# A change to a kernel

A Trainium2 kernel in raw Bass. Each change is traced through the code before it is run; then its result is given, and at the end why.

## The inputs

From the reference program:

~~~python
kernel_name = 'mk_gnn_preln_d4_gnn_r16_9cd523'
~~~

The reference program's inputs, by name, type and shape:

~~~text
x: float32 [625, 512]
src: int32 [20000]
dst: int32 [20000]
edge_weight: float32 [20000]
node_vec1: float32 [625, 1]
L0_gnn_W_conv: float32 [512, 128]
L0_gnn_b_conv: float32 [128]
L0_gnn_W_lin: float32 [128, 512]
L0_gnn_b_lin: float32 [512]
L1_gnn_W_l: float32 [512, 512]
L1_gnn_W_r: float32 [512, 512]
L1_gnn_b: float32 [512]
L2_gnn_f_w1: float32 [64, 16]
L2_gnn_f_b1: float32 [16]
L2_gnn_f_w2: float32 [16, 16]
L2_gnn_f_b2: float32 [16]
L2_gnn_s1_w: float32 [4, 16, 512]
L2_gnn_s1_b: float32 [4, 512]
L2_gnn_b1_w: float32 [4, 16, 512]
L2_gnn_b1_b: float32 [4, 512]
L2_gnn_wq: float32 [4, 512, 512]
L2_gnn_bq: float32 [4, 512]
L2_gnn_wk: float32 [4, 512, 512]
L2_gnn_bk: float32 [4, 512]
L2_gnn_wv: float32 [4, 512, 512]
L2_gnn_bv: float32 [4, 512]
L2_gnn_wo: float32 [4, 512, 512]
L2_gnn_bo: float32 [4, 512]
L2_gnn_s2_w: float32 [4, 16, 512]
L2_gnn_s2_b: float32 [4, 512]
L2_gnn_b2_w: float32 [4, 16, 512]
L2_gnn_b2_b: float32 [4, 512]
L2_gnn_m_w1: float32 [4, 512, 512]
L2_gnn_m_b1: float32 [4, 512]
L2_gnn_m_w2: float32 [4, 512, 512]
L2_gnn_m_b2: float32 [4, 512]
L3_gnn_W_f: float32 [512, 4, 64]
L3_gnn_att_src_f: float32 [4, 64]
L3_gnn_att_dst_f: float32 [4, 64]
L3_gnn_bias_f: float32 [256]
L3_gnn_W_b: float32 [512, 4, 64]
L3_gnn_att_src_b: float32 [4, 64]
L3_gnn_att_dst_b: float32 [4, 64]
L3_gnn_bias_b: float32 [256]
L3_gnn_W_fuse: float32 [512, 512]
L3_gnn_b_fuse: float32 [512]
L3_gnn_bn_gamma: float32 [512]
L3_gnn_bn_beta: float32 [512]
~~~

## The kernel

This version passes the check below. Parts that the changes do not touch are left out, as marked.

~~~python
from contextlib import ExitStack
import numpy as np
import concourse.bass as bass
from concourse import mybir
F32 = mybir.dt.float32
F32R = mybir.dt.float32r
BF16 = mybir.dt.bfloat16
F16 = mybir.dt.float16
I32 = mybir.dt.int32
ALU = mybir.AluOpType
ACT = mybir.ActivationFunctionType
AX = mybir.AxisListType
P = 128
N = 625
NT = (N + P - 1) // P
NP = NT * P
TAIL = N - (NT - 1) * P
HALF = NP // 2
D = 512
KT = D // P
E = 20000
GROUP = 512
CH = GROUP // P
NG = (E + GROUP - 1) // GROUP
ELAST = E - (NG - 1) * GROUP
WIN = 40
PASS_MUL = 2 ** 16 // WIN + 1
assert all((i * PASS_MUL) >> 16 == i // WIN for i in range(NP + 1))
HOT = 4
assert NG % HOT == 0 and NT * 2 * WIN <= 512
ACCW = NP + WIN
BLOCKS = 4
HEADS = 4
DH = D // HEADS
L3H = 4
L3C = D // (2 * L3H)
NJ = 2 * L3H
NF = 32
C16 = 16
EPS = 1e-5
NOEDGE = -1e30
RING = 6
STAGE = 2
LAG = 3
NBIG, NROW = 3, 2
PRE_BIG = ["src", "w", "base", "dst"] + [f"l0_{t}" for t in range(NT)] + ["z1", "cond", "hall"]
MID_BIG = ["degw", "degc", "agg"] + [f"l1_{t}" for t in range(NT)]
def norm_order(ln):
    return [f"c{ln}_0", f"c{ln}_1", f"t{ln}_0", f"c{ln}_2", f"t{ln}_1", f"c{ln}_3", f"t{ln}_2",
            f"c{ln}_4", f"t{ln}_3", f"t{ln}_4"]
def values_among(norm, at):
    steps = []
    for n in norm:
        steps += [f"v{t}" for t in range(NT) if at[t] == n] + [n]
    return steps + [f"v{t}" for t in range(NT) if at[t] is None]
def attention_order(scores_first):
    steps = []
    for k in range(HEADS * NT + LAG):
        scores = [("S", k)] if k < HEADS * NT else []
        kk = k - LAG
        turned = [("PV", kk // NT - 1)] if kk >= NT and kk % NT == 0 else []
        turned += [("T", kk)] if kk >= 0 else []
        steps += scores + turned if scores_first else turned + scores
    return steps + [("PV", HEADS - 1)]
ATT = attention_order(True)
ATT_ACT = attention_order(False)
V_MADE = ("c0_3", "c0_4", "t0_4", None, None)
V_READ = ("t0_3", "t0_4", None, None, None)
BLOCK_BIG = (norm_order(0) + [f"q{h}" for h in range(HEADS)] + [f"k{h}" for h in range(HEADS)]
             + [f"{a}{b}" for a, b in ATT] + norm_order(1) + [f"m{o}" for o in range(KT)])
L3_BIG = ([f"l3_{t}" for t in range(NT)] + [f"mt{t}" for t in range(NT)] + ["as"]
          + [f"am{j}" for j in range(NJ)] + ["vt"]
          + ["vb0"] + sum([[f"vb{j + 1}", f"va{j}"] if j < NJ - 1 else [f"va{j}"] for j in range(NJ)], [])
          + ["rec"] + [f"rb{k}" for k in range(KT)] + [f"f{o}" for o in range(KT)])
PRE_ROW = ["vec", "brow"] + [f"o{t}" for t in range(NT)]
MID_ROW = [f"z{t}" for t in range(NT)] + sum([[f"r{t}", f"a{t}"] for t in range(NT)], [])
ROW_SPARE = -3 * NT % NROW
BLOCK_ROW = [f"v{t}" for t in range(NT)] + [f"spare{i}" for i in range(ROW_SPARE)] + [f"wo{t}" for t in range(NT)] + [f"m2_{t}" for t in range(NT)]
L3_ROW = [f"H{t}" for t in range(NT)] + sum([[f"P{j}a", f"P{j}b"] for j in range(NJ)], []) + [f"y{t}" for t in range(NT)]
ROW_SPLIT = (3 * P, NP - 3 * P)
NE = 4
assert PRE_BIG.index("hall") == len(PRE_BIG) - 1 and PRE_BIG.index("hall") % NBIG == 2
BIG_SPARE = -len(BLOCK_BIG) % NBIG
# ... lines 84 to 86 left out
BIGB = len(BIG0)
BIGBLK = {n: BIGB + i for i, n in enumerate(BLOCK_BIG)}
BIG3 = {n: BIGB + BLOCKS * len(BLOCK_BIG) + i for i, n in enumerate(L3_BIG)}
ROW0 = {n: i for i, n in enumerate(PRE_ROW + MID_ROW)}
ROWB = len(ROW0)
ROWBLK = {n: ROWB + i for i, n in enumerate(BLOCK_ROW)}
ROW3 = {n: ROWB + BLOCKS * len(BLOCK_ROW) + i for i, n in enumerate(L3_ROW)}
Q_CONV, Q_LIN, Q_L, Q_R = 0, 1, 2, 2 + KT
RING_BLK = 2 + 2 * KT
PERBLK = 6 * KT
F_LOADS = 3 + 2 * 4
VECS = 3 * BLOCKS * KT + 4 * KT + 1
RING_L3 = RING_BLK + BLOCKS * PERBLK
S_COND = RING_BLK
S_BLK = S_COND + 4
S_PERBLK = PERBLK + 4
S_L3 = S_BLK + BLOCKS * S_PERBLK
assert PERBLK % RING == 0 and S_PERBLK % STAGE == 0
WV, WQ, WK, WO, W1, W2 = (KT * i for i in range(6))
LN_L1, LN_IN, LN_BLK = NT, 2 * NT, 3 * NT
LN_L3 = LN_BLK + NT + BLOCKS * 2 * NT
XN_L3 = LN_BLK
def wide(ap640):
    return ap640.rearrange("p (h n) -> p h n", h=2)
def build(nc, a, out):
    ctx = ExitStack()
    with ctx:
        def sb(name, shape, dt):
            return ctx.enter_context(nc.sbuf_tensor(name, shape, dt))
        def sem(name):
            return ctx.enter_context(nc.semaphore(name))
# ... lines 118 to 206 left out
        psum = ctx.enter_context(nc.psum_tensor("psum", [P, 2 * NBIG + NROW, D], F32))
# ... lines 208 to 210 left out
        def bwide(u):
            return big[u % NBIG][:, :, 0:HALF]
        def bflat(u):
            return big[u % NBIG][:, :, :].rearrange("p h n -> p (h n)")[:, 0:NP]
        def scat(b):
            return big[b // 2][:, b % 2, 0:NT * 2 * WIN]
        def brow(u):
            return row[u % NROW][:, :]
        big_full = sem("big_full")
        big_read = sem("big_read")
        row_full = sem("row_full")
# ... lines 222 to 314 left out
        def ld_count(n):
            dmas = {S_COND + i: 6 for i in range(4)}
            for b in range(BLOCKS):
                dmas |= {S_BLK + b * S_PERBLK + PERBLK + i: 6 for i in range(4)}
            return sum(16 * dmas.get(i, 1) for i in range(n % STAGE, n + 1, STAGE))
        LD_PERBLK = ld_count(S_BLK + S_PERBLK) - ld_count(S_BLK)
        def ringpart(m):
            return ringw[:, m % RING, 0, :], ringw[:, m % RING, 1, :]
        def wait_apart(eng, semaphore, value):
            eng.wait_ge(semaphore, value)
            if not isinstance(value, int):
                eng.nop(nofuse=True)
        block = ctx.enter_context(nc.Block())
        def item_used(eng, n):
            j, st = divmod(n, NT)
            if st < NT - 1:
                eng.wait_ge(p_used, j * (NT - 1) + st + 1)
            else:
                eng.wait_ge(row_full, ROW3[f"P{j}b"] + 1)
        def pool_l3(g, rstd_of, rest):
            def item(i):
                rest(S_L3 + i, ringpart(RING_L3 + i))
            item(2)
            for t in range(NT):
                rstd_of(LN_L3 + t, t)
            item(3)
            g.wait_ge(row_full, ROWB + BLOCKS * len(BLOCK_ROW))
            for t in range(NT):
                g.tensor_scalar(mask[:, t, :], mask[:, t, :], DH ** -0.5, flag[:, 3, t:t + 1], ALU.mult, ALU.add).then_inc(m3_up, 1)
            g.memset(Hx[:, :, :, L3C:2 * L3C], 1.0).then_inc(one_up, 1)
            for i in range(KT):
                item(KT + i)
            for n in range(NJ * NT):
                j, st = divmod(n, NT)
                if st < NT - 1:
                    g.wait_ge(e_up, j * (NT - 1) + st + 1)
                else:
                    g.wait_ge(big_read, BIG3[f"va{j}"] + 1)
                m = mask[:, st, :] if j < L3H else maskT[:, st, :]
                g.tensor_tensor(ebuf[n % NE], ebuf[n % NE], m, ALU.add).then_inc(em_up, 1)
            for o in range(KT):
                g.wait_ge(bn_up, 3 * o + 3)
                g.tensor_scalar(bnc[:, 0, o:o + 1], mv3[:, o, 1:2], EPS, 1.0, ALU.add, ALU.mult).then_inc(bn_eps_up, 1)
                g.wait_ge(bn_eps_up, o + 1)
                g.tensor_tensor(bnc[:, 1, o:o + 1], bnc[:, 0, o:o + 1], half[:, 0:1], ALU.pow).then_inc(bn_rstd_up, 1)
        def act_l3(act, high, turned_relu):
            def item(i):
                high(S_L3 + i, ringpart(RING_L3 + i)[0])
            act.wait_ge(row_read, ROWB + BLOCKS * len(BLOCK_ROW))
            for i, n in enumerate(("L3_gnn_att_src_", "L3_gnn_att_dst_")):
                for d in range(2):
                    act.dma_start(bias[:, i, d * L3H * L3C:(d + 1) * L3H * L3C],
                                  a[n + "fb"[d]].rearrange("h c -> (h c)").partition_broadcast(P)).then_inc(bias_ld, 16)
            act.activation(l3pick, ident[0:2 * NJ, 0:2 * NJ], ACT.Copy).then_inc(l3hi_up, 1)
            act.activation(l3pair.rearrange("p (j c) -> p j c", j=NJ), ident[0:NJ, 0:NJ].unsqueeze(2).broadcast_to([NJ, NJ, L3C]),
                           ACT.Copy).then_inc(l3hi_up, 1)
            for t in range(NT):
                if t < 4:
                    item(2 + t)
                turned_relu(BIG3[f"l3_{t}"], 0, t)
            for t in range(NT):
                act.wait_ge(row_full, ROW3[f"H{t}"] + 1)
                act.activation(Hx[:, t, :, :].rearrange("p k (s c) -> p k s c", s=3)[:, :, 0:3:2, :],
                               brow(ROW3[f"H{t}"]).rearrange("p (k s c) -> p k s c", k=NJ // 2, s=2), ACT.Copy).then_inc(hx_up, 1)
            act.wait_ge(big_read, BIG3["mt0"])
            for t in range(NT):
                act.wait_ge(big_full, BIG3[f"mt{t}"] + 1)
                act.activation(maskT[:, t, :], bflat(BIG3[f"mt{t}"]), ACT.Copy).then_inc(big_read, 1)
            item(6)
            item(7)
            def rows_high(name, rows):
                act.wait_ge(big_full, BIG3[name] + 1)
                act.activation(l3rows[0:rows, 0, :], bflat(BIG3[name])[0:rows, :], ACT.Copy).then_inc(l3hi_up, 1)
            def sums(j):
                mine, other = (j % 2) * L3C, (1 - j % 2) * L3C
                act.wait_ge(row_full, ROW3[f"P{j}b"] + 1)
                if j >= 2:
                    act.wait_ge(den_full, j - 1)
                for h in range(2):
                    act.activation(den_row[h][other:other + 1], brow(ROW3[f"P{j}{'ab'[h]}"])[other:other + 1, 0:ROW_SPLIT[h]], ACT.Copy).then_inc(den_up, 1)
                for h in range(2):
                    act.activation(comb[mine:mine + L3C, j // 2, h * ROW_SPLIT[0]:h * ROW_SPLIT[0] + ROW_SPLIT[h]],
                                   brow(ROW3[f"P{j}{'ab'[h]}"])[mine:mine + L3C, 0:ROW_SPLIT[h]], ACT.Copy).then_inc(row_read, 1)
            rows_high("as", NJ)
            rows_high("vt", 2 * NJ)
            act.wait_ge(as_up, 2)
            def comb_high(k):
                act.wait_ge(big_read, BIG3[f"rb{k}"] + 1)
                act.activation(combT[:, 0, k, :], comb[:, k, :], ACT.Identity, bias=l3col[:, 0, k:k + 1]).then_inc(comb_hi_up, 1)
            for n in range(NJ * NT):
                j, st = divmod(n, NT)
                act.wait_ge(em_up, n + 1)
                act.activation(ebuf[n % NE], ebuf[n % NE], ACT.Exp, bias=l3s[:, 4, st, j:j + 1]).then_inc(p_up, 1)
                if st == 0 and j:
                    sums(j - 1)
            sums(NJ - 1)
            rows_high("rec", NJ)
            for k in range(KT):
                comb_high(k)
            for o in range(KT):
                act.wait_ge(sh_up, 3 * o + 3)
                act.activation(fT[:, o, :], fT[:, o, :], ACT.Relu, bias=bnc[:, 3, o:o + 1], scale=bnc[:, 2, o:o + 1]).then_inc(fn_up, 1)
        def pe_l3(pe, turn_norm):
# ... lines 418 to 420 left out
            for t in range(NT):
# ... lines 422 to 425 left out
                for d in range(2):
                    def weight(k):
                        return [r[:, (k % 2) * w:(k % 2 + 1) * w] for r in ringpart(RING_L3 + 2 * d + k // 2)]
                    ins = row_mm(pe, brow(u)[:, d * w:(d + 1) * w], sum([parts(tile_of(yT, k, t), weight(k)) for k in range(KT)], []))
                ins.then_inc(row_full, 1)
            pe.wait_ge(m3_up, NT)
            for t in range(NT):
# ... lines 433 to 444 left out
            def spread(u, i, n):
                free_big(pe, u)
                pick = l3pick[0:n, i:i + 1].broadcast_to([n, P])
                wide_mm(pe, u, [(pick, l3rows[0:n, part, :]) for part in range(2)]).then_inc(big_full, 1)
# ... lines 449 to 458 left out
            def den_turn(j):
                at = (1 - j % 2) * L3C
                pe.wait_ge(den_up, 2 * j + 2)
                pe.wait_ge(row_read, ROW3[f"P{j}b"] + 1)
                for t in range(NT):
                    h, c = (0, t * P) if t < 3 else (1, t * P - ROW_SPLIT[0])
                    ins = pe.matmul(den_col[:, t * NJ + j:t * NJ + j + 1], den_row[h][at:at + 1, c:c + P], ident[at:at + 1, at:at + 1],
                                    start=True, stop=True, skip_group_check=True)
                ins.then_inc(den_full, 1)
# ... lines 468 to 470 left out
            for n in range(NJ * NT):
# ... lines 472 to 482 left out
                for h in range(2):
                    lo = h * ROW_SPLIT[0]
                    ins = pe.matmul(brow(ROW3[f"P{j}{'ab'[h]}"])[:, 0:ROW_SPLIT[h]], lhs, ebuf[n % NE][:, lo:lo + ROW_SPLIT[h]],
                                    start=(st == 0), stop=(st == NT - 1))
                ins.then_inc(*((p_used, 1) if st < NT - 1 else (row_full, 2)))
            den_turn(NJ - 1)
            u = BIG3["rec"]
# ... lines 490 to 506 left out
            for t in range(NT):
                u = ROW3[f"y{t}"]
                free_row(pe, u)
                for o in range(KT):
                    ins = pe.transpose(brow(u)[:, o * P:(o + 1) * P], fT[:, o, t * P:(t + 1) * P], ident[:, :])
                ins.then_inc(row_full, 1)
        def dve_l3(dve, tile_stats, relu_norm, step):
            f32 = lambda ap: ap.bitcast(F32)
# ... lines 515 to 530 left out
            dve.wait_ge(att_up, 2 * NT)
            dve.tensor_scalar(l3s[:, 3, :, :], l3s[:, 0, :, :], 0.8, None, ALU.mult).then_inc(as_up, 1)
            dve.tensor_scalar(l3s[:, 4, :, :], l3s[:, 0, :, :], 0.2, None, ALU.mult).then_inc(as_up, 1)
            def rows_rest(name, rows, nth):
                u = BIG3[name]
                dve.wait_ge(big_read, u)
                dve.wait_ge(l3hi_up, nth)
                dve.tensor_tensor(l3rows[0:rows, 1, :], bflat(u)[0:rows, :], f32(l3rows[0:rows, 0, :]), ALU.subtract).then_inc(big_read, 1)
# ... lines 539 to 558 left out
            def comb_rest(k):
                dve.wait_ge(comb_hi_up, k + 1)
                dve.scalar_tensor_tensor(combT[:, 1, k, :], comb[:, k, :], l3col[:, 0, k:k + 1], f32(combT[:, 0, k, :]),
                                         ALU.add, ALU.subtract).then_inc(comb_lo_up, 1)
            def second_branch(j):
                u = BIG3[f"vb{j}"]
                dve.wait_ge(big_full, u + 1)
                if j >= 2:
                    dve.wait_ge(big_read, BIG3[f"va{j - 2}"] + 1)
                dve.tensor_copy(wide(vbrow[j % 2]), bwide(u)).then_inc(big_read, 1)
# ... lines 569 to 582 left out
            sums = l3s[:, 2, :, :].rearrange("p t j -> p (t j)")
            dve.tensor_scalar(sums, den_col, 1e-16, None, ALU.add).then_inc(rec_up, 1)
            dve.wait_ge(rec_up, 1)
            dve.reciprocal(sums, sums).then_inc(rec_up, 1)
# ... lines 587 to 595 left out
            for o in range(KT):
                u = BIG3[f"f{o}"]
                dve.wait_ge(big_full, u + 1)
                dve.tensor_scalar(wide(fT[:, o, :]), bwide(u), l3col[:, 1, o:o + 1], None, ALU.add).then_inc(big_read, 1)
                dve.wait_ge(big_read, u + 1)
                for i, (lo, hi) in enumerate(((0, HALF), (HALF, N))):
# ... lines 602 to 611 left out
            for t in range(NT):
                u = ROW3[f"y{t}"]
                dve.wait_ge(row_full, u + 1)
                dve.tensor_tensor(x[:, t, :], x[:, t, :], brow(u), ALU.add).then_inc(row_read, 1)
        def finish(sp):
            for t in range(NT):
                sp.wait_ge(row_read, ROW3[f"y{t}"] + 1)
                rows = TAIL if t == NT - 1 else P
                sp.dma_start(out[t * P:t * P + rows, :], x[0:rows, t, :]).then_inc(stored, 16)
            sp.wait_ge(stored, 16 * NT)
        @block.sync
        def _(sp):
# ... lines 624 to 635 left out
            def stage(n, src, it=0):
                if n >= STAGE:
                    sp.wait_ge(split_done, n - STAGE + 1 + it * S_PERBLK)
                to = raw[:, n % STAGE, :]
                if len(src.shape) == 3:
                    to = to.rearrange("p (k c) -> p k c", k=src.shape[1])
                sp.dma_start(to, src).then_inc(raw_ld[n % STAGE], 16)
            def stage_cond(n, w, b, extra, it=0):
                sp.wait_ge(split_done, n - STAGE + 1 + it * S_PERBLK)
                for i in range(4):
                    sp.dma_start(raw[32 * i:32 * i + C16, n % STAGE, :], w).then_inc(raw_ld[n % STAGE], 16)
                sp.dma_start(raw[C16:P:32, n % STAGE, :], b.unsqueeze(0).broadcast_to([4, D])).then_inc(raw_ld[n % STAGE], 16)
                c = extra.shape[1]
                sp.dma_start(raw[C16 + 1:P:32, n % STAGE, :].rearrange("p (k c) -> p k c", c=c),
                             extra[0:4, :].unsqueeze(1).broadcast_to([4, D // c, c])).then_inc(raw_ld[n % STAGE], 16)
            def columns(w, h):
                return w[:, h * P:(h + 1) * P].rearrange("(k p) c -> p k c", p=P)
# ... lines 653 to 683 left out
                stage_cond(S_L3 - 4 + i, w[BLOCKS - 1], b[BLOCKS - 1], extra)
            for i, w in enumerate((a["L3_gnn_W_f"], a["L3_gnn_W_b"])):
                for j in range(2):
                    stage(S_L3 + 2 * i + j, w[2 * j * P:2 * (j + 1) * P].rearrange("(k p) h c -> p k (h c)", p=P))
            for i in range(KT):
                stage(S_L3 + KT + i, columns(a["L3_gnn_W_fuse"], i))
            finish(sp)
        def pool_l2(g, rstd_of, rest, rest_cond):
            for i in range(4):
                rest_cond(S_COND + i, i, behind=LN_IN + i - 1 if i else None)
                rstd_of(LN_IN + i, i)
            rstd_of(LN_IN + NT - 1, NT - 1)
            for i in range(2):
                rest(S_BLK + i, ringpart(RING_BLK + i))
            for t in range(NT):
                rstd_of(LN_BLK + t, NT + t)
            with g.Fori(0, BLOCKS) as it:
                def rests(q, first, last):
                    for i in range(first, last):
                        rest(S_BLK + q + i, ringpart(RING_BLK + q + i), it)
                def add_bias(ln, t, b):
                    g.wait_ge(y1_up, it * 2 * NT + ln * NT + t + 1)
                    g.tensor_tensor(z[:, t, :], z[:, t, :], bias[:, b, :], ALU.add).then_inc(xb_up, 1)
                rests(WV, 2, KT)
                rests(WQ, 0, 2)
                for t in range(NT):
                    g.wait_ge(vhi_up, it * NT + t + 1)
                    g.tensor_tensor(vrow[:, 1, t, :], vbuf[:, t % 2, :], vrow[:, 0, t, :].bitcast(F32), ALU.subtract).then_inc(vlo_up, 1)
                rests(WQ, 2, KT)
                rests(WK, 0, 2)
                g.wait_ge(bias_ld, 48 * it + 48)
                for t in range(NT):
                    add_bias(0, t, 1)
                    rests(WK + 2 + t, 0, 1)
                rests(WO + NT - 2, 0, KT + 4 - NT)
                for k in range(HEADS * NT):
# ... lines 720 to 723 left out
                    rstd_of(LN_BLK + it * 2 * NT + NT + t, t)
                rests(W1, 2, KT)
                for t in range(NT):
                    add_bias(1, t, 2)
                    if t in (1, 2):
                        rests(W2, t - 1, t)
                rests(W2, 2, KT)
                for i in range(4):
                    tile = LN_BLK + (it + 1) * 2 * NT + i
                    rest_cond(S_BLK + PERBLK + i, i, it, behind=tile - 2 if i >= 2 else None)
                    if i >= 1:
                        rstd_of(tile - 1, NT + i - 1)
                for i in range(2):
                    rest(S_BLK + S_PERBLK + i, ringpart(RING_BLK + i), it)
                    rstd_of(LN_BLK + (it + 1) * 2 * NT + 3 + i, NT + 3 + i)
        @block.gpsimd
        def _(g):
            own = [0]
            def step(ins):
                own[0] += 1
                ins.then_inc(gstep, 1)
                g.wait_ge(gstep, own[0])
            step(g.memset(ident[:, :], 0.0))
            g.affine_select(out=ident[:, :], in_=ident[:, :], compare_op=ALU.not_equal, fill=1.0, base=0,
                            pattern=[[-1, P]], channel_multiplier=1).then_inc(const0, 1)
            g.memset(ones[:, :], 1.0).then_inc(const0, 1)
            step(g.memset(half[:, :], -0.5))
# ... lines 751 to 763 left out
            for i in range(8):
                if i:
                    g.wait_ge(cb_one, i)
                g.affine_select(out=fcol[:, 2:3], in_=fcol[:, 2:3], compare_op=ALU.not_equal, fill=1.0,
                                base=-(32 * (i // 2) + C16 + i % 2), pattern=[[0, 1]], channel_multiplier=1).then_inc(cb_one, 1)
            def rstd_of(i, slot):
                wait_apart(g, aggr_up, i + 1)
                g.tensor_scalar(veps[:, slot:slot + 1], mv[:, slot, 1:2], EPS, 1.0, ALU.add, ALU.mult).then_inc(eps_up, 1)
                g.wait_ge(eps_up, i + 1)
                g.tensor_tensor(rstd[:, slot:slot + 1], veps[:, slot:slot + 1], half[:, 0:1], ALU.pow).then_inc(rstd_up, 1)
            def rest(n, to, it=0):
                g.wait_ge(shi_up, n + 1 + it * S_PERBLK)
                g.tensor_tensor(to[1], raw[:, n % STAGE, :], to[0].bitcast(F32), ALU.subtract).then_inc(split_done, 1)
            def rest_cond(n, kind, it=0, behind=None):
                if behind is None:
                    g.wait_ge(split_done, n + it * S_PERBLK)
                else:
                    g.wait_ge(rstd_up, behind + 1)
                r = raw[:, n % STAGE, :]
                to = condw[:, kind, :]
                g.wait_ge(shi_up, n + 1 + it * S_PERBLK)
                lo = slice(P // 2, P)
                g.tensor_tensor(to[lo, :], r[lo, :], to[lo, :].bitcast(F32), ALU.subtract).then_inc(split_done, 1)
                g.wait_ge(split_done, n + 1 + it * S_PERBLK)
            for t in range(NT):
                rstd_of(t, t)
# ... lines 790 to 820 left out
            pool_l3(g, rstd_of, rest)
        def act_l2(act, high):
            with act.Fori(0, BLOCKS) as it:
                nb, nr = it * len(BLOCK_BIG), it * len(BLOCK_ROW)
                def highs(q, first, last):
                    for i in range(first, last):
                        high(S_BLK + q + i, ringpart(RING_BLK + q + i)[0], it)
                def turned(ln, t):
                    u = BIGBLK[f"t{ln}_{t}"]
                    act.wait_ge(big_full, u + nb + 1)
                    act.activation(yT[:, 0, :, t * P:(t + 1) * P], bflat(u)[:, 0:D].rearrange("p (k n) -> p k n", k=KT),
                                   ACT.Copy).then_inc(yhi_up, 1)
                act.wait_ge(row_read, ROWB + nr)
                for i, b in enumerate(("bv", "bo", "m_b2")):
                    act.dma_start(bias[:, i, :], a["L2_gnn_" + b][it].partition_broadcast(P)).then_inc(bias_ld, 16)
                for n in values_among([f"t0_{t}" for t in range(NT)], V_READ):
                    t = int(n[-1])
                    if n[0] == "v":
                        act.wait_ge(row_read, ROWBLK[n] + nr + 1)
                        act.activation(vrow[:, 0, t, :], vbuf[:, t % 2, :], ACT.Copy).then_inc(vhi_up, 1)
                        continue
                    if t < 4:
                        highs((WV, WQ)[t // 2], (t + 2) % KT, (t + 2) % KT + 1)
                    turned(0, t)
                highs(WQ, 2, KT)
                highs(WK, 0, 2)
                for i, to in enumerate((qT, kT)):
                    for h in range(HEADS):
                        u = BIGBLK["qk"[i] + str(h)]
                        act.wait_ge(big_full, u + nb + 1)
                        act.activation(wide(to[:, 0, h, :]), bwide(u), ACT.Identity,
                                       bias=bqk[:, i, bass.ds(it * KT + h, 1)]).then_inc(qkhi_up, 1)
                        n = i * HEADS + h + 2
                        highs((WK, WO, W1)[n // KT], n % KT, n % KT + 1)
                for what, k in ATT_ACT:
# ... lines 856 to 868 left out
                for t in range(NT):
                    turned(1, t)
                    if t == 2:
                        act.wait_ge(row_full, ROWBLK["wo4"] + nr + 1)
                    if t >= 2:
                        highs((W1, W1, W2)[t - 2], (2, 3, 0)[t - 2], (3, 4, 1)[t - 2])
                highs(W2, 1, 2)
                for o in range(KT):
                    act.wait_ge(big_read, BIGBLK[f"m{o}"] + nb + 1)
                    act.activation(kT[:, 0, o, :], rbuf[:, o % 2, :], ACT.Copy).then_inc(hhi_up, 1)
                    if o < 2:
                        highs(W2, 2 + o, 3 + o)
                    else:
                        for i in (2 * o - 4, 2 * o - 3):
                            high(S_BLK + PERBLK + i, condw[:, i, :], it)
                for i in range(2):
                    high(S_BLK + S_PERBLK + i, ringpart(RING_BLK + i)[0], it)
        @block.scalar
        def _(act):
            def high(n, to, it=0):
                act.wait_ge(raw_ld[n % STAGE], ld_count(n) + it * LD_PERBLK)
                act.activation(to, raw[:, n % STAGE, :], ACT.Copy).then_inc(shi_up, 1)
            act.wait_ge(const1, 4)
            act.dma_start(tmp64[0][:, 0:N], a["node_vec1"].rearrange("n o -> o n").broadcast_to([2 * NF, N])).then_inc(f_ld, 16)
            act.dma_start(f_w1[:, :], a["L2_gnn_f_w1"]).then_inc(f_ld, 16)
            act.dma_start(fcol[0:C16, 3:4], a["L2_gnn_f_b1"].unsqueeze(1)).then_inc(f_ld, 16)
            for i in range(4):
                act.dma_start(f_w2[:, 32 * i:32 * i + C16], a["L2_gnn_f_w2"]).then_inc(f_ld, 16)
                act.dma_start(fcol[32 * i:32 * i + C16, 2:3], a["L2_gnn_f_b2"].unsqueeze(1)).then_inc(f_ld, 16)
# ... lines 898 to 901 left out
            def turned_relu(u, i, t):
                act.wait_ge(big_full, u + 1)
                act.activation(yT[:, 0, :, t * P:(t + 1) * P], bflat(u)[:, 0:D].rearrange("p (k n) -> p k n", k=KT),
                               ACT.Relu).then_inc(yhi_up, 1)
# ... lines 906 to 932 left out
            for t in range(NT):
                act.activation(adj[:, 0, t, :], cnt_acc[:, t, :], ACT.Copy,
                               accum_out=flag[:, 0, t:t + 1]).then_inc(chi_up, 1)
            act.wait_ge(row_full, ROW0["o4"] + 1)
            high(RING + 1, ringpart(RING + 1)[0])
            for t in range(NT):
                turned_relu(BIG0[f"l1_{t}"], NT + t, t)
            for t in range(NT):
                act.wait_ge(row_full, ROW0[f"z{t}"] + 1)
                act.activation(vrow[:, 0, t, :], brow(ROW0[f"z{t}"]), ACT.Copy).then_inc(zhi_up, 1)
                if t == NT - 1:
                    for m in range(RING + 2, RING_BLK):
                        high(m, ringpart(m)[0])
                act.wait_ge(clamp_up, t + 1)
                act.activation(mask[:, t, :], mask[:, t, :], ACT.Ln).then_inc(ln_up, 1)
            for t in range(NT):
                if t:
                    high(S_COND + t - 1, condw[:, t - 1, :])
                act.wait_ge(row_read, ROW0[f"a{t}"] + 1)
                if t >= 2:
                    act.wait_ge(l1p_up, t - 1)
                act.activation(sg[:, t % 2, :], t2[:, t % 2, :], ACT.Sigmoid).then_inc(gate_up, 1)
            for i in range(2):
                high(S_BLK + i, ringpart(RING_BLK + i)[0])
            act_l2(act, high)
            act_l3(act, high, turned_relu)
        def wide_mm(pe, u, terms):
            for i, (l, r) in enumerate(terms):
                for h in range(2):
                    ins = pe.matmul(big[u % NBIG][:, h, 0:HALF], l, r[:, h * HALF:(h + 1) * HALF],
                                    start=(i == 0), stop=(i == len(terms) - 1))
            return ins
        def row_mm(pe, to, terms):
            for i, (l, r) in enumerate(terms):
                ins = pe.matmul(to, l, r, start=(i == 0), stop=(i == len(terms) - 1))
            return ins
        def parts(l, r):
            return [(l[0], r[0]), (l[0], r[1]), (l[1], r[0])]
        def free_big(pe, u, it=0):
            if u >= NBIG:
                pe.wait_ge(big_read, u - NBIG + 1 + it)
        def free_row(pe, u, it=0):
            if u >= NROW:
                pe.wait_ge(row_read, u - NROW + 1 + it)
        def turn(pe, u, src, n):
            for k in range(n):
                ins = pe.transpose(bflat(u)[:, k * P:(k + 1) * P], src[:, k * P:(k + 1) * P], ident[:, :])
            return ins
        def wcol(m, k):
            return [w[:, k * P:(k + 1) * P] for w in ringpart(m)]
        def tile_of(t2, k, t):
            return [t2[:, s, k, t * P:(t + 1) * P] for s in range(2)]
        def both(t2, k):
            return [t2[:, s, k, :] for s in range(2)]
        def pe_l2(pe):
            pe.wait_ge(condT_up, 2)
            with pe.Fori(0, BLOCKS) as it:
                nb, nr, ns = it * len(BLOCK_BIG), it * len(BLOCK_ROW), it * S_PERBLK
                def cond(ln, t):
                    u = BIGBLK[f"c{ln}_{t}"]
                    free_big(pe, u, nb)
                    if t == 0:
                        pe.wait_ge(split_done, S_COND + 2 * ln + 2 + ns)
                    for i in range(2):
                        ins = pe.matmul(big[u % NBIG][:, i, :], condT[:, t * P:(t + 1) * P], condw[:, 2 * ln + i, :], start=True, stop=True)
                    ins.then_inc(big_full, 1)
                def turn_y(ln, t):
                    u = BIGBLK[f"t{ln}_{t}"]
                    free_big(pe, u, nb)
                    pe.wait_ge(big_read, BIGBLK[f"c{ln}_{t}"] + nb + 1)
                    turn(pe, u, ybuf[:, t % 2, :], KT).then_inc(big_full, 1)
                def values(t):
                    u = ROWBLK[f"v{t}"]
                    free_row(pe, u, nr)
                    pe.wait_ge(big_read, BIGBLK[f"t0_{t}"] + nb + 1)
                    if t == 0:
                        pe.wait_ge(split_done, S_BLK + WV + KT + ns)
                    row_mm(pe, brow(u)[:, :], sum([parts(tile_of(yT, k, t), ringpart(RING_BLK + WV + k)) for k in range(KT)], [])).then_inc(
                        row_full, 1 + ROW_SPARE * (t == NT - 1))
                for n in values_among(norm_order(0), V_MADE):
# ... lines 1013 to 1016 left out
                for i in range(2):
                    for h in range(HEADS):
                        u = BIGBLK["qk"[i] + str(h)]
                        free_big(pe, u, nb)
                        q = (WQ, WK)[i] + h
                        pe.wait_ge(split_done, S_BLK + q + 1 + ns)
                        wide_mm(pe, u, sum([parts(wcol(RING_BLK + q, k), both(yT, k)) for k in range(KT)], [])).then_inc(big_full, 1)
                for what, k in ATT:
                    u = BIGBLK[f"{what}{k}"]
# ... lines 1026 to 1038 left out
                pe.wait_ge(big_read, BIGBLK["PV3"] + nb + 1)
                pe.wait_ge(split_done, S_BLK + WO + KT + ns)
                def out_row(t):
                    u = ROWBLK[f"wo{t}"]
                    free_row(pe, u, nr)
                    row_mm(pe, brow(u)[:, :], sum([parts(tile_of(qT, h, t), ringpart(RING_BLK + WO + h)) for h in range(HEADS)], [])).then_inc(row_full, 1)
                out_row(0)
                rows = 1
# ... lines 1047 to 1052 left out
                for o in range(KT):
                    u = BIGBLK[f"m{o}"]
                    free_big(pe, u, nb)
                    pe.wait_ge(split_done, S_BLK + W1 + o + 1 + ns)
                    wide_mm(pe, u, sum([parts(wcol(RING_BLK + W1 + o, k), both(yT, k)) for k in range(KT)], [])).then_inc(
                        big_full, 1 + BIG_SPARE * (o == KT - 1))
                pe.wait_ge(hlo_up, (it + 1) * KT)
                pe.wait_ge(split_done, S_BLK + W2 + KT + ns)
                for t in range(NT):
                    u = ROWBLK[f"m2_{t}"]
                    free_row(pe, u, nr)
                    row_mm(pe, brow(u)[:, :], sum([parts(tile_of(kT, k, t), ringpart(RING_BLK + W2 + k)) for k in range(KT)], [])).then_inc(row_full, 1)
        @block.tensor
        def _(pe):
# ... lines 1067 to 1081 left out
            def turn_norm(u, i, t):
                free_big(pe, u)
                pe.wait_ge(xn_up, i + 1)
                turn(pe, u, xn[:, t % 2, :], KT).then_inc(big_full, 1)
# ... lines 1086 to 1088 left out
            pe.wait_ge(vec_ld, 16 * 9)
            pe.transpose(brow(u)[:, 0:VECS], vec[:, :], ident[0:VECS, 0:VECS]).then_inc(row_full, 1)
            u = BIG0["z1"]
            free_big(pe, u)
# ... lines 1093 to 1100 left out
            pe.wait_ge(split_done, Q_LIN + 1)
            row_mm(pe, brow(u)[:, :], parts([bc_hl[:, 0, :], bc_hl[:, 1, :]], ringpart(Q_LIN))).then_inc(row_full, 1)
            u = BIG0["cond"]
            free_big(pe, u)
# ... lines 1105 to 1148 left out
            for t in range(NT):
                u = ROW0[f"o{t}"]
                free_row(pe, u)
                row_mm(pe, brow(u)[:, :], parts([aT[:, s, t * P:(t + 1) * P] for s in range(2)], ringpart(Q_LIN))).then_inc(row_full, 1)
            for t in range(NT):
                turn_norm(BIG0[f"l1_{t}"], LN_L1 + t, t)
            pe.wait_ge(split_done, Q_L + KT)
            for t in range(NT):
                u = ROW0[f"z{t}"]
                free_row(pe, u)
                pe.wait_ge(big_read, BIG0[f"l1_{t}"] + 1)
                row_mm(pe, brow(u)[:, :], sum([parts(tile_of(yT, k, t), ringpart(Q_L + k)) for k in range(KT)], [])).then_inc(row_full, 1)
            pe.wait_ge(split_done, Q_R + KT)
            pe.wait_ge(clo_up, NT)
            for t in range(NT):
                u = ROW0[f"r{t}"]
                free_row(pe, u)
                row_mm(pe, brow(u)[:, :], sum([parts(tile_of(yT, k, t), ringpart(Q_R + k)) for k in range(KT)], [])).then_inc(row_full, 1)
                u = ROW0[f"a{t}"]
                pe.wait_ge(row_read, ROW0["z4"] + 1)
                free_row(pe, u)
                row_mm(pe, brow(u)[:, :], sum([parts(tile_of(adj, st, t), both(vrow, st)) for st in range(NT)], [])).then_inc(row_full, 1)
            pe_l2(pe)
            pe_l3(pe, turn_norm)
        def dve_l2(dve, tile_stats, normalise, f32):
            dve.wait_ge(mask_up, NT)
            for t in range(NT):
# ... lines 1176 to 1178 left out
                dve.wait_ge(xn_up, LN_IN + t + 1)
                dve.tensor_scalar(z[:, t, :], xn[:, t % 2, :], 0.0, None, ALU.max).then_inc(z_up, 1)
                dve.wait_ge(z_up, t + 1)
                tile_stats(LN_BLK + t, NT + t, z[:, t, :])
            with dve.Fori(0, BLOCKS) as it:
# ... lines 1184 to 1197 left out
                def turned_rest(ln, t):
                    u = BIGBLK[f"t{ln}_{t}"]
                    dve.wait_ge(yhi_up, 2 * NT + it * 2 * NT + ln * NT + t + 1)
                    dve.tensor_tensor(yT[:, 1, :, t * P:(t + 1) * P], bflat(u)[:, 0:D].rearrange("p (k n) -> p k n", k=KT),
                                      f32(yT[:, 0, :, t * P:(t + 1) * P]), ALU.subtract).then_inc(big_read, 1)
                def residual(name, t, xb, i, slot):
                    u = ROWBLK[f"{name}{t}"]
                    dve.wait_ge(row_full, u + nr + 1)
                    dve.wait_ge(xb_up, xb)
                    dve.tensor_tensor(z[:, t, :], brow(u)[:, :], z[:, t, :], ALU.add).then_inc(row_read, 1)
                    dve.wait_ge(row_read, u + nr + 1)
                    tile_stats(i, slot, z[:, t, :])
                def values(t):
                    u = ROWBLK[f"v{t}"]
                    dve.wait_ge(bias_ld, 48 * it + 48)
                    dve.wait_ge(row_full, u + nr + 1)
                    if t >= 2:
                        dve.wait_ge(vlo_up, it * NT + t - 1)
                    dve.tensor_tensor(vbuf[:, t % 2, :], brow(u), bias[:, 0, :], ALU.add).then_inc(
                        row_read, 1 + ROW_SPARE * (t == NT - 1))
# ... lines 1218 to 1274 left out
        def _(dve):
            own = [0]
            def step(ins):
                own[0] += 1
                ins.then_inc(dstep, 1)
                dve.wait_ge(dstep, own[0])
            def f32(ap):
                return ap.bitcast(F32)
# ... lines 1283 to 1308 left out
            step(dve.tensor_copy(span_i[:, 0:1], span[:, 1:2]))
            dve.tensor_scalar(span_i[:, 1:2], span_i[:, 0:1], 16, None, ALU.arith_shift_right).then_inc(w_ready, 1)
            step(dve.tensor_copy(w_part[:, 0, :, :], w_col[:, :, :]))
            for i in (1, 2):
# ... lines 1313 to 1317 left out
            def tile_stats(i, slot, src):
                dve.bn_stats(stats[:, slot, :], src).then_inc(st_up, 1)
                wait_apart(dve, st_up, i + 1)
                dve.bn_aggr(mv[:, slot, :], stats[:, slot, :]).then_inc(aggr_up, 1)
            def normalise(i, ixn, slot, src, t):
                dve.wait_ge(rstd_up, i + 1)
                dve.tensor_scalar(xn[:, t % 2, :], src, mv[:, slot, 0:1], rstd[:, slot:slot + 1],
                                  ALU.subtract, ALU.mult).then_inc(xn_up, 1)
            def turned_rest(u, i, t):
                dve.wait_ge(yhi_up, i + 1)
                dve.scalar_tensor_tensor(yT[:, 1, :, t * P:(t + 1) * P], bflat(u)[:, 0:D].rearrange("p (k n) -> p k n", k=KT),
                                         0.0, f32(yT[:, 0, :, t * P:(t + 1) * P]), ALU.max, ALU.subtract).then_inc(big_read, 1)
            def relu_norm(first, slot0, names, yfirst):
                for t in range(NT + 1):
                    if t < NT:
                        if t >= 2:
                            dve.wait_ge(big_full, names[t - 2] + 1)
                        normalise(first + t, first + t, slot0 + t, x[:, t, :], t)
                    if t >= 1:
                        turned_rest(names[t - 1], yfirst + t - 1, t - 1)
# ... lines 1338 to 1345 left out
            MAGIC = 1.5 * 2.0 ** 23
            step(dve.tensor_scalar(kf, ph, float(1 / (2 * np.pi)), MAGIC, ALU.mult, ALU.add))
            step(dve.tensor_scalar(kf, kf, MAGIC, None, ALU.subtract))
            TURN_HI = 6.28125
# ... lines 1350 to 1356 left out
            u = ROW0["vec"]
            dve.wait_ge(row_full, u + 1)
            dve.tensor_copy(cols[:, :], brow(u)[:, 0:VECS]).then_inc(row_read, 1)
            dve.wait_ge(row_read, u + 1)
            u = BIG0["z1"]
            dve.wait_ge(big_full, u + 1)
            z1 = mask[0:C16, 1, :]
            dve.tensor_scalar(wide(z1), big[u % NBIG][0:C16, :, 0:HALF], fcol[0:C16, 3:4], None, ALU.add).then_inc(big_read, 1)
            step(dve.tensor_scalar(bc_hl[:, 0, :], ones[:, :], bconv[:, 0:1], None, ALU.mult))
            dve.scalar_tensor_tensor(bc_hl[:, 1, :], ones[:, :], bconv[:, 0:1], f32(bc_hl[:, 0, :]), ALU.mult, ALU.subtract).then_inc(bconv_up, 1)
# ... lines 1367 to 1369 left out
            dve.wait_ge(col_ld, 16 * 2)
            dve.wait_ge(row_full, u + 1)
            dve.tensor_tensor(bias[:, 0, :], brow(u)[:, :], bias[:, 0, :], ALU.add).then_inc(row_read, 1)
            u = BIG0["cond"]
            dve.wait_ge(cb_one, 8)
            dve.wait_ge(big_full, u + 1)
            ct = mask[:, 4, :]
            dve.tensor_scalar(wide(ct), bwide(u), fcol[:, 2:3], None, ALU.add).then_inc(big_read, 1)
            dve.wait_ge(big_read, u + 1)
            step(dve.tensor_copy(condT[:, :], ct))
# ... lines 1380 to 1383 left out
            with dve.Fori(0, passes + 1) as kp:
                def hot(g, b):
                    dve.wait_ge(scat_full, kp * NG + g + 1)
                    for j in range(CH - 1):
                        ins = dve.tensor_scalar(hot_src[b][:, j, :], iota16[:, :], src_col[:, j, bass.ds(g, 1)], None, ALU.is_equal)
                    ins.then_inc(hot_src_up, 1)
                    dve.tensor_tensor(hot_dst[:, b, :, 0:WIN], iota16[:, 0:WIN].unsqueeze(1).broadcast_to([P, CH, WIN]),
                                      dst_rel[:, :, bass.ds(g, 1)].broadcast_to([P, CH, WIN]), ALU.is_equal).then_inc(hot_dst_up, 1)
                def add(g, b):
                    w0 = dve.value_load(base_i[0:1, bass.ds(g, 1)], min_val=0, max_val=NP)
                    dve.wait_ge(scat_full, kp * NG + g + HOT + 1)
                    dve.wait_ge(scat_read, kp * NG + g + HOT)
                    win = adjacc[:, :, :, bass.ds(w0, WIN)]
                    dve.tensor_tensor(win, scat(b).rearrange("p (t c n) -> p t c n", t=NT, c=2), win, ALU.add).then_inc(scat_read, 1)
# ... lines 1398 to 1404 left out
                for b in range(HOT):
                    add(NG - HOT + b, b)
                dve.tensor_scalar(dst_rel[:, :, :], dst_rel[:, :, :], float(WIN), None, ALU.subtract).then_inc(pass_up, 1)
                dve.tensor_scalar(base_f[0:1, :], base_f[0:1, :], float(WIN), float(NP), ALU.add, ALU.min).then_inc(pass_up, 1)
                dve.wait_ge(pass_up, kp * 3 + 2)
# ... lines 1410 to 1415 left out
            def own_sums(name, to):
                u = BIG0[name]
                dve.wait_ge(big_full, u + 1)
                for t in range(NT):
                    ins = dve.tensor_tensor_reduce(xn[:, t // KT, (t % KT) * P:(t % KT + 1) * P], bflat(u)[:, t * P:(t + 1) * P],
                                                   ident[:, :], 1.0, 0.0, ALU.mult, ALU.add, to[:, t:t + 1])
                ins.then_inc(big_read, 1)
                dve.wait_ge(big_read, u + 1)
# ... lines 1424 to 1484 left out
NAMES = (
# ... lines 1486 to 1493 left out
def kernel(**inputs):
# ... lines 1495 to 1500 left out
    for name in NAMES:
        v = np.ascontiguousarray(inputs[name])
        arrays["in_" + name] = v
        aps[name] = nc.dram_tensor("in_" + name, v.shape, mybir.dt.from_np(v.dtype), kind="ExternalInput").ap()
    out = nc.dram_tensor("out_x", (N, D), F32, kind="ExternalOutput").ap()
# ... lines 1506 to 1509 left out
~~~

## The check

Each version is built for the chip and then run in the instruction-level simulator with its race detector on. The run must end, and the outputs must be finite and agree with the reference within bounds. A version can fail by a data race, a semaphore race, a deadlock, NaN or inf, wrong values, a read of memory that it has not written, or a refusal by the build. The simulator fills memory that was never written with NaN and refuses most reads of bytes that still belong to an earlier tile.

## Change 1, to the kernel above

~~~diff
--- before.py
+++ after.py
@@ -64,7 +64,7 @@
     return steps + [("PV", HEADS - 1)]
 ATT = attention_order(True)
 ATT_ACT = attention_order(False)
-V_MADE = ("c0_3", "c0_4", "t0_4", None, None)
+V_MADE = ("t0_3", "t0_4", None, None, None)
 V_READ = ("t0_3", "t0_4", None, None, None)
 BLOCK_BIG = (norm_order(0) + [f"q{h}" for h in range(HEADS)] + [f"k{h}" for h in range(HEADS)]
              + [f"{a}{b}" for a, b in ATT] + norm_order(1) + [f"m{o}" for o in range(KT)])
@@ -334,10 +334,10 @@
         def pool_l3(g, rstd_of, rest):
             def item(i):
                 rest(S_L3 + i, ringpart(RING_L3 + i))
-            item(2)
-            for t in range(NT):
-                rstd_of(LN_L3 + t, t)
-            item(3)
+            for i in range(4):
+                item(i)
+                rstd_of(LN_L3 + i, i)
+            rstd_of(LN_L3 + NT - 1, NT - 1)
             g.wait_ge(row_full, ROWB + BLOCKS * len(BLOCK_ROW))
             for t in range(NT):
                 g.tensor_scalar(mask[:, t, :], mask[:, t, :], DH ** -0.5, flag[:, 3, t:t + 1], ALU.mult, ALU.add).then_inc(m3_up, 1)
@@ -369,8 +369,8 @@
             act.activation(l3pair.rearrange("p (j c) -> p j c", j=NJ), ident[0:NJ, 0:NJ].unsqueeze(2).broadcast_to([NJ, NJ, L3C]),
                            ACT.Copy).then_inc(l3hi_up, 1)
             for t in range(NT):
-                if t < 4:
-                    item(2 + t)
+                for i in range((0, 2, 4, 5, 6)[t], (2, 4, 5, 6, 6)[t]):
+                    item(i)
                 turned_relu(BIG3[f"l3_{t}"], 0, t)
             for t in range(NT):
                 act.wait_ge(row_full, ROW3[f"H{t}"] + 1)
@@ -693,9 +693,7 @@
                 rest_cond(S_COND + i, i, behind=LN_IN + i - 1 if i else None)
                 rstd_of(LN_IN + i, i)
             rstd_of(LN_IN + NT - 1, NT - 1)
-            for i in range(2):
-                rest(S_BLK + i, ringpart(RING_BLK + i))
-            for t in range(NT):
+            for t in range(3):
                 rstd_of(LN_BLK + t, NT + t)
             with g.Fori(0, BLOCKS) as it:
                 def rests(q, first, last):
@@ -704,6 +702,9 @@
                 def add_bias(ln, t, b):
                     g.wait_ge(y1_up, it * 2 * NT + ln * NT + t + 1)
                     g.tensor_tensor(z[:, t, :], z[:, t, :], bias[:, b, :], ALU.add).then_inc(xb_up, 1)
+                for i in range(2):
+                    rests(WV, i, i + 1)
+                    rstd_of(LN_BLK + it * 2 * NT + 3 + i, NT + 3 + i)
                 rests(WV, 2, KT)
                 rests(WQ, 0, 2)
                 for t in range(NT):
@@ -733,9 +734,6 @@
                     rest_cond(S_BLK + PERBLK + i, i, it, behind=tile - 2 if i >= 2 else None)
                     if i >= 1:
                         rstd_of(tile - 1, NT + i - 1)
-                for i in range(2):
-                    rest(S_BLK + S_PERBLK + i, ringpart(RING_BLK + i), it)
-                    rstd_of(LN_BLK + (it + 1) * 2 * NT + 3 + i, NT + 3 + i)
         @block.gpsimd
         def _(g):
             own = [0]
@@ -830,6 +828,9 @@
                     act.wait_ge(big_full, u + nb + 1)
                     act.activation(yT[:, 0, :, t * P:(t + 1) * P], bflat(u)[:, 0:D].rearrange("p (k n) -> p k n", k=KT),
                                    ACT.Copy).then_inc(yhi_up, 1)
+                highs(WV, 0, 2)
+                act.wait_ge(row_full, ROWB + nr)
+                highs(WV, 2, KT)
                 act.wait_ge(row_read, ROWB + nr)
                 for i, b in enumerate(("bv", "bo", "m_b2")):
                     act.dma_start(bias[:, i, :], a["L2_gnn_" + b][it].partition_broadcast(P)).then_inc(bias_ld, 16)
@@ -839,8 +840,8 @@
                         act.wait_ge(row_read, ROWBLK[n] + nr + 1)
                         act.activation(vrow[:, 0, t, :], vbuf[:, t % 2, :], ACT.Copy).then_inc(vhi_up, 1)
                         continue
-                    if t < 4:
-                        highs((WV, WQ)[t // 2], (t + 2) % KT, (t + 2) % KT + 1)
+                    if 1 <= t <= 2:
+                        highs(WQ, t - 1, t)
                     turned(0, t)
                 highs(WQ, 2, KT)
                 highs(WK, 0, 2)
@@ -881,8 +882,6 @@
                     else:
                         for i in (2 * o - 4, 2 * o - 3):
                             high(S_BLK + PERBLK + i, condw[:, i, :], it)
-                for i in range(2):
-                    high(S_BLK + S_PERBLK + i, ringpart(RING_BLK + i)[0], it)
         @block.scalar
         def _(act):
             def high(n, to, it=0):
@@ -952,8 +951,6 @@
                 if t >= 2:
                     act.wait_ge(l1p_up, t - 1)
                 act.activation(sg[:, t % 2, :], t2[:, t % 2, :], ACT.Sigmoid).then_inc(gate_up, 1)
-            for i in range(2):
-                high(S_BLK + i, ringpart(RING_BLK + i)[0])
             act_l2(act, high)
             act_l3(act, high, turned_relu)
         def wide_mm(pe, u, terms):
~~~

### Trace

1. Hunks, in order.
- `V_MADE`: PE order of values v0..v4 among c0/t0 steps (row banks, ring slots of WV).
- `pool_l3`: items 0..3 of L3 weights, each followed by an `rstd_of(LN_L3 + i, i)`; touches `split_done`, `eps_up`, `rstd_up`, veps/rstd slots 0..4.
- `act_l3`: items 0,1 / 2,3 / 4 / 5 before `turned_relu` 0,1,2,3; touches ring slots, `shi_up`.
- `pool_l2`, before the loop: the two WV rests go, and `rstd_of(LN_BLK + t, ...)` runs for t 0..2 only.
- `pool_l2`, loop head: WV0, rstd of tile 3, WV1, rstd of tile 4 added.
- `pool_l2`, loop tail: two rests and two `rstd_of` of the next block's tiles 3, 4 removed.
- `act_l2` head: highs WV0,1, a wait on `row_full`, highs WV2,3.
- `act_l2` t0 loop: WQ0 at t=1, WQ1 at t=2.
- `act_l2` tail and the scalar block: the two highs for the next WV0,1 removed.

2. Constants: NT=5, KT=4, RING=6, STAGE=2, PERBLK=24, S_PERBLK=28, RING_BLK=10, S_BLK=14, S_L3=14+4*28=126, RING_L3=106. LN_L1=5, LN_IN=10, LN_BLK=15, LN_L3=15+5+40=60. BLOCK_ROW has 5+1+5+5=16 entries.

3. `V_MADE`. `values_among` now gives PE c0,c1,t0,c2,t1,c3,t2,c4,v0,t3,v1,t4,v2,v3,v4. ACT reads with `V_READ`, which places v0 before t0_3 and v1 before t0_4. Could the ACT queue wait for a value that PE makes too late? ACT's v0 copy follows t0_2, and PE issues v0 before t0_3, so v0 does not depend on a later ACT step. v2 comes after t0_4 on both sides. The row index order v0..v4 is kept, so `free_row` thresholds still match. The DVE order lies in left-out lines of dve_l2; no claim about it is needed for what follows.

4. Ring slots at the `act_l2` head. WV0,1 go to m=10,11, slots 4,5. At it=0 these held Q_L+2, Q_L+3 (m=4,5), last read by the z rows; ACT has already waited `row_full` of z4. At it>=1 they held W1+2, W1+3 (m offset 18,19), read by m2 and m3; ACT has waited `big_read` of `m3` in the preceding loop. Closed.

5. WV2,3 go to slots 0,1. At it>=1 these held W2+0,1, read by the m2_t rows. Is m2_4 done? `act.wait_ge(row_full, ROWB + nr)` with nr=16*it needs every row of the preceding block, the spare one counted by `1 + ROW_SPARE * (t == NT - 1)`. At it=0 it needs all r and a rows, which ends Q_R's use. WQ0,1 in slots 2,3 (W2+2,3 or Q_R+2,3) fall behind the same wait. WQ2,3 take slots 4,5 after ACT's v4 step, whose `row_read` comes after PE's v4. No overwrite hazard appears.

6. Does the head lock ACT and Pool together? ACT's WV2 needs its raw load, which needs `split_done` of WV0; Pool does WV0 first. WV3 needs WV1, which on Pool follows `rstd_of` tile 3, which waits `aggr_up` from DVE's residual of m2_3. That residual needs PE's row and `xb_up`, already issued by Pool. Nothing there waits for ACT's head. The in-block order is live on the printed lines.

7. Stage counts. Each ACT `high` and each Pool `rest` keep the stream order n = ...: block 0 starts with 14, 15 at the loop head, and block 3 ends at n = 14+3*28+27 = 125. L3 then starts at 126: ACT does item 0,1 at t=0, Pool does item 0 first. Both sides agree with `shi_up >= n + 1`, here 127 for item 0.

8. Norm counts in Pool are taken next, because calls moved across the loop boundary. `rstd_of(i, slot)` increments `eps_up` once and then does `g.wait_ge(eps_up, i + 1)`. So call number i must be preceded by i earlier calls.
- Before the loop: 0..14, then 15,16,17. Total 18. The L1 calls sit in left-out lines, untouched by the diff; the old chain required exactly indices 5..9 there for `LN_IN` to follow.
- it=0: head 18, 19; attention part `LN_BLK + it * 2 * NT + NT + t` gives 20..24; tail `tile - 1` for i=1,2,3 with tile=25+i gives 25,26,27.
- it=1: head 28, 29; 30..34; 35,36,37.
- it=3: head 48, 49; 50..54; 55, 56, 57.
The loop ends with 18+4*10 = 58 calls, indices 0..57.

9. Who does 58 and 59 now? Formerly the loop tail of it=3 did `rstd_of(LN_BLK + (it + 1) * 2 * NT + 3 + i, ...)`, 15+40+3=58 and 59. That block is removed; the new head copy would reach 58 only in a fifth iteration, and `Fori(0, BLOCKS)` has four. `pool_l3` starts with `item(0)` and then `rstd_of(LN_L3 + 0, 0)`, index 60. No line covers 58 or 59.

10. Run that call. `wait_apart(g, aggr_up, 61)`: DVE's stats come from `tile_stats`; the L3 producers are in left-out lines of dve_l3, but both outcomes are examined. If 61 arrives, the `tensor_scalar` raises `eps_up` from 58 to 59, then `g.wait_ge(eps_up, 61)` follows. Only Pool's own `rstd_of` increments `eps_up` in the printed code, and Pool is the engine waiting. If 61 does not arrive, Pool stops one line earlier. Pool is stuck in either case.

11. Consequence: `rstd_up` stays at 58. DVE's `normalise` for L3, `dve.wait_ge(rstd_up, i + 1)` with i=60, needs 61. `pe.wait_ge(xn_up, ...)` in `turn_norm`, ACT's `turned_relu`, and ACT's item 3 (its raw slot waits for Pool's item 1) all stay behind it. `finish` never stores.

12. Remaining place: `act_l3` items 2,3 at t=1, 4 at t=2, 5 at t=3. Item 4, 5 land in slots (106+4)%6=2 and 3, which held W2+2,3 of block 3; ACT has waited `row_read` for all block rows. Harmless.

13. Forecast: the in-loop reshuffle keeps slots and counts aligned, yet the rotation of two norm calls into the loop head leaves the last block's pair without an owner. `eps_up` is two short at `rstd_of(60, 0)` on every schedule, so the run should stop there with Pool waiting on itself. No race or bad value was found ahead of it.

Verdict before the run: it deadlocks (chance of passing: 3 in 100).

### Result

The version deadlocked.

~~~text
DeadlockException: Deadlock detected!
simulate(): machine quiescent with 40 timeline(s) still parked — deadlock:
  core 0 I-1021: parked on SemWait { wait: SyncWait { sync_type: semaphore, id: 144, ant_name: Some("eps_up"), wait_mode: sem_ge_imm, wait_value: Some(61), wait_reg: None }, receive_overhead_ns: 35 }
  core 0 I-1818: parked on SemWait { wait: SyncWait { sync_type: semaphore, id: 100, ant_name: Some("big_full"), wait_mode: sem_ge_imm, wait_value: Some(333), wait_reg: None }, receive_overhead_ns: 8 }
[cut]
~~~

## Trying a fix

Steps 8 to 10 found this fault. Parked I-1021 waits for `eps_up` 61, the `i + 1` of `rstd_of(LN_L3 + 0, 0)`, whose own increment reaches only 59. The wait for `big_full` 333 is likely ACT's for `l3_0`; the message is cut after it. Calls 58 and 59 have to be restored before it.

~~~diff
--- before.py
+++ after.py
@@ -335,4 +335,6 @@
             def item(i):
                 rest(S_L3 + i, ringpart(RING_L3 + i))
+            for i in range(2):
+                rstd_of(LN_L3 - 2 + i, NT + 3 + i)
             for i in range(4):
                 item(i)
~~~

The two calls use indices 58 and 59 and slots 8 and 9, as the removed tail did, so call 60 raises `eps_up` to 61. They wait only for block 3's last statistics, whose `xb_up` Pool has already given. Items 0 to 3 then alternate with calls 60 to 63, and ACT supplies each pair in time. The risk is a second fault in the L3 order, or a left-out DVE or SP line that disagrees with it; the printed lines show none. Chance of passing: 88 in 100.

The patched version passed the check.

The check passes, so the two calls close the count, and the L3 order that the forecast doubted holds on the simulator; the patched version was not run on a chip. This is a cure that keeps the rotation. It gives up the old tail's order, where item 0 came before the first norm and item 1 stood between the two. The end of `pool_l2`, after the `Fori`, would serve as well. The tie of `big_full` to `l3_0` rests on left-out lines.

## Why change 1 failed

The rule comes from the code: `rstd_of(i, slot)` adds one to `eps_up` and waits for `i + 1`, so the indices have to be called without a gap. Before the change the loop's tail issued the next block's pair, also in the last iteration, where no block follows. L3 needs those calls for the counting, not for their values. A chip would hang too: the Trainium skill's page on debugging hangs names unsatisfiable semaphore waits as a cause.

The trace in hindsight. The forecast was right, by the real cause, and steps 8 to 10 decided it. Step 8 inferred the left-out L1 calls, and the pass bears that count out. Step 10 left two outcomes open for the L3 statistics; the parked wait stands behind the `aggr_up` wait in `rstd_of`, so the first one occurred. Step 3 left the DVE order of the values open; the patched version keeps the new `V_MADE` and passes, which settles that order for the check. Step 6 names the residual of `m2_3` as the source of tile 3's statistics; that holds only from the second block on. In block 0 they come from `tile_stats(LN_BLK + t, NT + t, z[:, t, :])` before DVE's loop. No second fault showed.

To carry over. When a counted call is rotated from a loop's tail to its head, add up the calls before, inside and after the loop, and find who now issues the last iteration's share before the first absolute wait behind the loop.
